# A change to a kernel

A Trainium2 kernel in Tile. Each change is traced through the code before it is run; then its result is given, and at the end why.

## The inputs

The reference program's inputs, by name, type and shape:

~~~text
x: float32 [16, 192, 64, 64]
L0_conv_m0: float32 [192, 3, 1]
L0_conv_m1: float32 [192, 3, 3]
L0_conv_m2: float32 [192, 3, 3]
L0_conv_m3: float32 [192, 1, 3]
L0_conv_b0: float32 [192, 3, 1]
L0_conv_b1: float32 [192, 3, 1]
L0_conv_b2: float32 [192, 3, 1]
L0_conv_b3: float32 [192, 1, 1]
L0_conv_f0: float32 [192, 3, 1]
L0_conv_f1: float32 [192, 3, 1]
L0_conv_f2: float32 [192, 3, 1]
L1_conv_W: float32 [192, 960]
L1_conv_b: float32 [192]
L2_conv_x_proj_weight: float32 [4, 38, 192]
L2_conv_dt_projs_weight: float32 [4, 192, 6]
L2_conv_dt_projs_bias: float32 [4, 192]
L2_conv_A_logs: float32 [768, 16]
L2_conv_Ds: float32 [768]
L3_conv_w3: float32 [192, 1, 3, 3]
L3_conv_w5: float32 [192, 1, 5, 5]
L3_conv_wh: float32 [192, 1, 1, 7]
L3_conv_wv: float32 [192, 1, 7, 1]
L3_conv_pw: float32 [192, 192]
L3_conv_gamma: float32 [192]
L3_conv_beta: float32 [192]
~~~

## The kernel

This version passes the check below. Parts that the changes do not touch are left out, as marked.

~~~python
from contextlib import ExitStack
import numpy as np
import concourse.bass as bass
import concourse.tile as tile
from concourse import mybir
from concourse.bass import ds
from concourse.masks import make_identity
from concourse._compat import with_exitstack
F32 = mybir.dt.float32
BF16 = mybir.dt.bfloat16
AF = mybir.ActivationFunctionType
ALU = mybir.AluOpType
AX = mybir.AxisListType
PSUM = bass.MemoryType.PSUM
DRAM = bass.MemoryType.DRAM
P = 128
C = 192
NT = 3
HW = 64
L = HW * HW
BLOCKS = [(0, 0), (1, 0), (0, 1), (1, 1), (2, 1), (1, 2), (2, 2)]
INTO = [[(n, ji) for n, (ji, jo) in enumerate(BLOCKS) if jo == j] for j in range(NT)]
NG = 6
GR = 96
K, N, R = 4, 16, 6
LC = 1024
# ... lines 27 to 37 stand in the diff
    def __getattr__(self, name):
        call = getattr(self._engine, name)
        def run(*args, **kw):
            return self._tc.keep_in_program_order(call(*args, **kw))
        return run
class _Engines:
    def __init__(self, tc, in_order):
        nc = tc.nc
        of = (lambda e: _InOrder(tc, e)) if in_order else (lambda e: e)
        self.pe, self.act, self.dve = of(nc.tensor), of(nc.scalar), of(nc.vector)
        self.gps, self.sp = of(nc.gpsimd), of(nc.sync)
# ... lines 49 to 67 left out
def conv_preact_kernel(ctx: ExitStack, tc: tile.TileContext, a: dict):
# ... lines 69 to 72 left out
    def row_tiles(ap):
        return ap.rearrange("(j p) l -> p j l", p=P)
    dram = ctx.enter_context(tc.tile_pool(name="dram", bufs=1, space=DRAM))
    x1_d = dram.tile([NT * P, L], F32, name="x1_d")
    S = HW + 6
    x3_d = dram.tile([npair, NT, P, S, S], F32, name="x3_d")
    z_d = dram.tile([npair, NT * P, L], F32, name="z_d")
# ... lines 80 to 83 left out
    const = ctx.enter_context(tc.tile_pool(name="const", bufs=1))
    ident = const.tile([P, P], F32, name="ident")
    make_identity(nc, ident)
    BP = 96
    pick = const.tile([BP, 2 * N], BF16, name="pick")
    pick_mix = const.tile([BP, N, 2, 64], BF16, name="pick_mix")
    for part in range(3):
        rows = slice(32 * part, 32 * part + 32)
        nc.vector.tensor_copy(pick[rows, :], ident[rows, rows])
    for half in range(2):
        nc.vector.tensor_copy(
            pick_mix[:, :, half, :],
            pick[:, N * half : N * half + N].unsqueeze(2).to_broadcast([BP, N, 64]),
        )
    def load(name, shape, pool=const):
        t = pool.tile(shape, F32, name="t_" + name, tag="t_" + name)
# ... lines 100 to 108 stand in the diff
    b1c = load("b1c", [P, NT])
    wc = const.tile([P, NT, 7, 7], F32, name="wc")
    one_c = const.tile([P, 1], F32, name="one_c")
# ... lines 112 to 118 stand in the diff
    bias1 = const.tile([GR, NG, 2], F32, name="bias1")
    bias2 = const.tile([GR, NG, 2], F32, name="bias2")
    bias3 = const.tile([P, NT, 2], F32, name="bias3")
# ... lines 122 to 129 stand in the diff
        rows = shape[0]
        e = pool.tile([P] + shape[1:], F32, name="sp_e", tag="sp_e")[:rows]
        w1 = pool.tile([P] + shape[1:], F32, name="sp_w", tag="sp_w")[:rows]
        ln = pool.tile([P] + shape[1:], F32, name="sp_l", tag="sp_l")[:rows]
        nc.scalar.activation(e, v, AF.Abs, bias=bias)
        nc.scalar.activation(o, v, AF.Relu, bias=bias)
        nc.scalar.activation(e, e, AF.Exp, scale=-1.0)
        nc.scalar.activation(ln, e, AF.Ln, bias=1.0)
        nc.vector.tensor_scalar(w1, e, 1.0, -1.0, ALU.add, ALU.add)
        nc.gpsimd.tensor_tensor(e, e, w1, ALU.subtract)
        nc.gpsimd.tensor_tensor(ln, ln, e, ALU.add)
        nc.gpsimd.tensor_tensor(o, o, ln, ALU.add)
    exp_and_ln()
    nc.scalar.activation(a_neg, a_neg, AF.Exp)
    nc.vector.tensor_scalar(a_neg, a_neg, -1.0, None, ALU.mult)
    with tc.tile_pool(name="prep", bufs=1) as prep, tc.tile_pool(
        name="prep_ps", bufs=2, space=PSUM
    ) as pps:
# ... lines 148 to 173 left out
        for i, (src, dst) in enumerate(((bias0, bias1), (bias1, bias2))):
# ... lines 175 to 197 left out
        for g in range(NG):
# ... lines 199 to 211 left out
            for o, n, m, b in ((0, GR, w2, 1), (GR, 32, w23, 1), (P + GR, 32, w3[:, g, :], 2)):
                nc.vector.tensor_scalar(wt[:, g, o : o + n], m, tf[:, b, g : g + 1], None, ALU.mult)
# ... lines 214 to 225 left out
        ):
            nc.vector.tensor_tensor(part, part, w, ALU.add)
        for j in range(NT):
            diag = prep.tile([P, PE_TAPS, P], F32, name="diag", tag="diag", bufs=2)
            for t, (ty, tx) in enumerate(TAPS[:PE_TAPS]):
                nc.gpsimd.tensor_scalar(
                    diag[:, t, :], ident, wc[:, j, ty, tx : tx + 1], None, ALU.mult
                )
            nc.sync.dma_start(out=diag_d[:, j, :, :], in_=diag)
    class Made:
        def __init__(self, n):
            def d(name, shape, dtype=F32):
# ... lines 238 to 250 stand in the diff
    inside = slice(3, 3 + HW)
    nc.gpsimd.memset(X, 0.0)
    def rows_of(at, n):
        return X[:, 3 + at // HW : 3 + (at + n) // HW, inside]
    def image(ap):
        return ap.rearrange("p (h w) -> p h w", w=HW)
    def columns(ap):
        return ap.rearrange("p (h w) -> p w h", w=HW)
    def normalise(eng, o, v, gm, rstd, j):
        eng.tensor_scalar(o, v, gm[:, j : j + 1], rstd[:, j : j + 1], ALU.subtract, ALU.mult)
    def on_scalar(E, o, v, less, rstd, j):
        E.act.activation(o, v, AF.Identity, bias=less[:, j : j + 1])
        E.act.activation(o, o, AF.Copy, scale=rstd[:, j : j + 1])
    class Banks:
        def __init__(self, pool, many):
            self._pool, self._turn, self._many = pool, 0, many
        def __call__(self, name, which=None):
# ... lines 268 to 274 stand in the diff
        d2 = stat.tile([P, NT], F32, name="d2", tag="d2")
        half = stat.tile([P, NT], F32, name="half", tag="half")
        aside = E.in_order
        small = E.gps if aside else E.dve
        small.memset(half, -0.5)
        for j in tiles:
            E.dve.bn_aggr(mv[:, j, :], st[:, j, :, :].rearrange("p c s -> p (c s)"))
        mean, d2, half, mv = mean[:, :m], d2[:, :m], half[:, :m], mv[:, :m, :]
        gm, rstd = gm[:, :m], rstd[:, :m]
        if aside:
            E.act.copy(mean, mv[:, :, 0])
        else:
            E.dve.tensor_copy(mean, mv[:, :, 0])
        def mean_of(src):
            s = ps("gn_sum")
            for jo in tiles:
                into = [x for x in INTO[jo] if x[1] in tiles]
                for n, (b, ji) in enumerate(into):
                    E.pe.matmul(
                        s[:, jo : jo + 1],
                        grp[:, b, :],
                        src[:, ji : ji + 1],
# ... lines 297 to 301 left out
        s = yield from mean_of(mean)
        if aside:
            E.act.activation(gm, s, AF.Copy, scale=1.0 / 6.0)
        else:
            E.dve.tensor_scalar(gm, s, 1.0 / 6.0, None, ALU.mult)
        small.tensor_tensor(d2, mean, gm, ALU.subtract)
        small.tensor_tensor(d2, d2, d2, ALU.mult)
        small.tensor_tensor(d2, d2, mv[:, :, 1], ALU.add)
        yield
        s = yield from mean_of(d2)
        if aside:
            E.act.activation(d2, s, AF.Copy, scale=1.0 / 6.0)
            E.gps.tensor_scalar(d2, d2, 1e-5, None, ALU.add)
# ... lines 315 to 323 stand in the diff
                got = {}
                def load(u):
                    if u < 4 * NT:
                        j, c = divmod(u, 4)
                        got[u] = pool.tile([P, 1024], F32, name="f0x")
                        E.sp.dma_start(
                            out=got[u], in_=row_tiles(x_in[i])[:, j, 1024 * c : 1024 * c + 1024]
# ... lines 331 to 333 left out
                for u in range(4 * NT):
                    yield
                    load(u + 2)
                    j, c = divmod(u, 4)
                    x = got.pop(u)
                    def stats(x=x, j=j, c=c):
                        for h in range(2):
                            E.dve.bn_stats(
                                sts[0][:, j, 2 * c + h, :], x[:, 512 * h : 512 * h + 512]
                            )
                    E.later(stats)
            yield
            yield from group_norm(E, sts[0], stat, ps, gms[0], rstds[0])
            yield
# ... lines 348 to 355 stand in the diff
    def layer0(i, E, ps, deep, st, gm, rstd):
        with tc.tile_pool(name="l0w", bufs=1) as w_, tc.tile_pool(name="l0x", bufs=3) as xk, tc.tile_pool(
            name="l0", bufs=2
        ) as wk, tc.tile_pool(name="l0t", bufs=1) as tk:
            less = w_.tile([P, NT], F32, name="less")
            E.act.activation(less, gm, AF.Copy, scale=-1.0)
            wm = w_.tile([P, NG, P + GR], F32, name="wms")
            wt = w_.tile([GR, NG, 2 * P], F32, name="wts")
            E.sp.dma_start(out=wm, in_=wm_d)
            E.sp.dma_start(out=wt, in_=wt_d)
            biases = (bias0, bias1, bias2)
            last = slice(GR, P)
            def stream(chunks, no):
                xs, xns, m0s, lus, tails = {}, {}, {}, {}, []
                def load(at):
                    if at < len(chunks):
                        ci = chunks[at]
                        j, c = divmod(ci, 8)
                        xs[ci] = xk.tile([P, 512], F32, name="l0_x", tag=f"l0_x{no}")
                        E.sp.dma_start(
                            out=xs[ci], in_=row_tiles(x_in[i])[:, j, 512 * c : 512 * c + 512]
                        )
                def norm(at):
                    if at < len(chunks):
                        ci = chunks[at]
                        xns[ci] = wk.tile([P, 512], F32, name="l0_xn", tag=f"l0_xn{no}")
                        on_scalar(E, xns[ci], xs[ci], less, rstd, ci // 8)
# ... lines 383 to 386 left out
                        m0s[u] = wk.tile([P, 2, 512], F32, name="m0", tag=f"m0{no}")
# ... lines 388 to 397 left out
                def add(o, w, v):
                    E.pe.matmul(o, w, v, start=False, stop=True, skip_group_check=True)
                def out(ci, q, p, s):
                    rows = slice(32 * q, 32 * q + 32)
                    E.act.activation(
# ... lines 403 to 405 left out
                        bias=bias3[rows, ci // 8, s : s + 1],
# ... lines 407 to 439 left out
                def first(u, s):
                    if u < len(units):
# ... lines 442 to 444 left out
                        tanh(v, v, 0, g, s, scale=sp0[:, g : g + 1])
                def close(before):
                    if before is not None:
                        ci, q, g, ba, t2 = before
                        for s in (1, 0):
                            add(ba[s], wt[:, g, P:], t2[:, s, :])
# ... lines 451 to 460 left out
                for s in range(2):
                    first(0, s)
                yield "l0"
                before = None
                for u, (ci, q) in enumerate(units):
# ... lines 466 to 468 left out
                    m0 = m0s.pop(u)
                    if q == 0:
                        lus[ci] = wk.tile([P, 2, 512], F32, name="lu", tag=f"lu{no}")
                    close(before)
                    x_rows(u + 1)
                    yield "l0"
# ... lines 475 to 481 stand in the diff
                    if q == 1:
                        norm(at + 1)
                    yield "l0"
                    for s in (1, 0):
                        advance()
                        E.pe.matmul(ba[s], wm[:, g, GR:], m0[:, s, :], start=True, stop=True)
                        add(ba[s], wt[:, g, :P], t1[:, s, :])
                        first(u + 1, s)
                        tanh(t2[:, s, :], ba[s][:GR], 2, g, s)
                        if q == 3 and s == 0:
                            load(at + 2)
                            xns.pop(ci)
                        yield "l0"
                    before = ci, q, g, ba, t2
# ... lines 496 to 500 left out
            streams = [stream(list(range(n, 8 * NT, 3)), n) for n in range(3)] if deep else [
                stream(list(range(8 * NT)), 0)
            ]
            while streams:
                kind = None
                for g in list(streams):
                    kind = next(g, streams)
                    if kind is streams:
                        streams.remove(g)
                if streams:
                    yield kind
# ... lines 512 to 518 stand in the diff
            xps, xrs, after = {}, {}, []
            def rows(c):
                return max(8 * c - 1, 0), min(8 * c + 9, HW)
            def load(c):
                if c < 8:
                    r0, r1 = rows(c)
                    xp = xps[c] = xk.tile([P, NT, 10, 66], F32, name="l1_xp")
                    E.gps.memset(xp[:, :, :, 0:1], 0.0)
                    E.gps.memset(xp[:, :, :, 65:66], 0.0)
                    if c == 0:
                        E.gps.memset(xp[:, :, 0, 1:65], 0.0)
                    if c == 7:
                        E.gps.memset(xp[:, :, 9, 1:65], 0.0)
                    for j in range(NT):
                        E.sp.dma_start(
                            out=xp[:, j, r0 - 8 * c + 1 : r1 - 8 * c + 1, 1:65],
                            in_=image(row_tiles(x1_d)[:, j, HW * r0 : HW * r1]),
                        )
            def load_r(c):
                if c < 8:
                    for j in range(NT):
                        xrs[c, j] = rk.tile([P, 512], F32, name="l1_xr")
                        E.sp.dma_start(
                            out=xrs[c, j], in_=row_tiles(x1_d)[:, j, 512 * c : 512 * c + 512]
                        )
            def norm(c, j):
                if c < 8:
                    r0, r1 = rows(c)
                    v = xps[c][:, j, r0 - 8 * c + 1 : r1 - 8 * c + 1, 1:65]
                    normalise(E.gps, v, v, gm, rstd, j)
            def done(c, jo, p):
                x = xrs.pop((c, jo))
                yield
                yield
                E.dve.scalar_tensor_tensor(x, p, b1c[:, jo : jo + 1], x, ALU.add, ALU.add)
                yield
                E.later(lambda: E.dve.bn_stats(st[:, jo, c, :], x))
                E.sp.dma_start(out=row_tiles(o.x2)[:, jo, 512 * c : 512 * c + 512], in_=x)
                yield
            def advance():
                for g in list(after):
                    if next(g, after) is after:
                        after.remove(g)
            load(0)
            load_r(0)
            yield
            for j in range(NT):
                norm(0, j)
                yield
            for c in range(8):
                at = 0
                for jo in range(NT):
                    p = ps("l1_p")
                    n, last = 0, 5 * len(INTO[jo]) - 1
                    for b, ji in INTO[jo]:
                        for s, (dy, dx) in enumerate(((0, 0), (0, 1), (0, -1), (1, 0), (-1, 0))):
                            E.pe.matmul(
                                p,
                                w1[:, b, s, :],
                                xps[c][:, ji, 1 + dy : 9 + dy, 1 + dx : 65 + dx],
                                start=(n == 0),
                                stop=(n == last),
                            )
                            n += 1
                            at += 1
                            if at == 4:
                                load(c + 1)
                            if at == 8:
                                load_r(c + 1)
                            if at in (15, 20, 25):
                                norm(c + 1, at // 5 - 3)
                            yield 0.57
                            advance()
                    after.append(done(c, jo, p))
            while after:
                yield
                advance()
            yield
    def project(o, E, ps):
        with tc.tile_pool(name="pjw", bufs=1) as w_, tc.tile_pool(name="pjx", bufs=3) as xk:
            less = w_.tile([P, NT], F32, name="less")
            E.act.activation(less, o.gm, AF.Copy, scale=-1.0)
            proj = w_.tile([P, NT, 2 * P + K * RD], F32, name="projs")
            E.sp.dma_start(out=proj, in_=a["proj"])
            xns = {}
            def load(c):
                if c < 8:
                    xns[c] = xk.tile([P, NT, 512], F32, name="pj_x")
                    for j in range(NT):
                        E.sp.dma_start(
                            out=xns[c][:, j, :],
                            in_=row_tiles(o.x2)[:, j, 512 * c : 512 * c + 512],
                        )
            after = []
            def norm(c, j):
                if c < 8:
                    on_scalar(E, xns[c][:, j, :], xns[c][:, j, :], less, o.rstd, j)
            def done(to, c, m, p):
                yield
# ... lines 618 to 624 stand in the diff
                    if next(g, after) is after:
                        after.remove(g)
            load(0)
            load(1)
# ... lines 629 to 633 left out
            for c in range(8):
                for at, (to, d0, m) in enumerate(
                    ((o.b, 0, P), (o.c, P, P), (o.dt, 2 * P, K * RD))
                ):
                    p = ps("pj_p")[:m]
                    for j in range(NT):
                        E.pe.matmul(
                            p, proj[:, j, d0 : d0 + m], xns[c][:, j, :], start=(j == 0), stop=(j == NT - 1)
# ... lines 642 to 645 left out
                    after.append(done(to, c, m, p))
                xns.pop(c)
                load(c + 2)
            while after:
                yield
                advance()
            yield
    def split(o, E):
# ... lines 654 to 660 stand in the diff
                    bts[m] = two.tile([P, LC], F32, name="bt")
                    E.sp.dma_start(out=bts[m][64:128, :], in_=o.b[64:128, LC * m : LC * m + LC])
            def load_dt(m):
                if m < NC_:
                    dts[m] = one.tile([2 * RD, LC], F32, name="dtn")
                    E.sp.dma_start(
                        out=dts[m].rearrange("p (h w) -> p h w", w=LC // HW),
                        in_=image(o.dt[: 2 * RD, :])[:, :, 16 * m : 16 * m + 16],
                    )
            load(0)
            load_dt(0)
            for _ in range(5):
                yield
            for m in range(NC_):
# ... lines 675 to 685 stand in the diff
                E.sp.dma_start(out=o.dtp[:, cs], in_=dt)
                load_dt(m + 1)
                for part in range(3):
                    h = one.tile([P, LC], BF16, name="part", tag=f"part{part}")
                    E.act.copy(h, bt)
                    if part < 2:
                        E.gps.tensor_tensor(bt, bt, h, ALU.subtract)
                    yield
                    for at, k in enumerate(ORDER):
                        E.sp.dma_start(
                            out=o.bp[k, 32 * part : 32 * part + 32, cs],
                            in_=h[32 * at : 32 * at + 32, :],
                        )
                yield
    def load_bp(sp, o, k, at):
# ... lines 701 to 706 stand in the diff
        for h in range(2):
            sp.dma_start(
                out=dt[32 * h : 32 * h + RD, :],
# ... lines 710 to 720 stand in the diff
    def load_first(o):
        k = ORDER[0]
# ... lines 723 to 753 stand in the diff
                    for m in range(NC_):
# ... lines 755 to 761 stand in the diff
                return v[:, at // HW : (at + n) // HW, :]
            def next_bp(t):
                if t < T:
                    j, k, at, first = todo[t]
                    bps[t] = load_bp(E.sp, o, k, at)
            def next_dt(t):
# ... lines 768 to 773 stand in the diff
                    E.sp.dma_start(out=xns[j], in_=row_tiles(o.x2)[:, j, :])
            less = p3.tile([P, NT], F32, name="less")
            E.act.activation(less, o.gm, AF.Copy, scale=-1.0)
            def norm_xn(j, part):
# ... lines 778 to 792 stand in the diff
                    1: ((0, slice(0, 64)), (1, slice(64, P))),
# ... lines 794 to 808 stand in the diff
                made[t] = delta, du
            def decay(s):
                t, n = divmod(s, N)
                j, k, at, first = todo[t]
                dA = dAs[s] = da.tile([P, LC], F32, name="dA")
                E.table(TANH)
                E.act.activation(dA, made[t][0], AF.Exp, scale=a_neg[:, k, j, n : n + 1])
            def spread(s):
                t, n = divmod(s, N)
                j, k, at, first = todo[t]
                pbt = pbs[s] = pb.tile([P, LC], F32, name="pbt")
                w = [
                    pick[:, n : n + 1].to_broadcast([BP, P]),
                    pick_mix[:, n, :, :].rearrange("p a b -> p (a b)"),
                    pick[:, N + n : N + n + 1].to_broadcast([BP, P]),
                ][j]
                for c in range(LC // 512):
                    cs = slice(512 * c, 512 * c + 512)
                    E.pe.matmul(pbt[:, cs], w, bps[t][:, cs], start=True, stop=True)
            def product(s):
                E.dve.tensor_tensor(pbs[s], made[s // N][1], pbs[s], ALU.mult)
            def scan(s):
                t, n = divmod(s, N)
# ... lines 832 to 882 stand in the diff
                elif k == 3:
                    of = [(ident, lambda: Xt[:, at : at + 512])]
                elif k == 2:
# ... lines 886 to 892 stand in the diff
                    E.later(lambda h=h: E.dve.bn_stats(st3[:, j, h, :], rows_of(512 * h, 512)))
# ... lines 894 to 906 stand in the diff
            gstep = iter(())
            gm0, rstd0, less0 = (p3.tile([P, NT], F32, name=f"first{n}") for n in range(3))
            def first_norm():
                yield from group_norm(E, st3, p3, ps, gm0, rstd0, range(2))
                E.act.activation(less0[:, 0:1], gm0[:, 0:1], AF.Copy, scale=-1.0)
            gn0 = first_norm()
# ... lines 913 to 930 stand in the diff
                    decay(s + 3)
                if s + 2 < total:
# ... lines 933 to 957 stand in the diff
                    E.between()
            E.between()
            for _ in gn0:
                pass
            return less0, rstd0
    def layer3(i, st3, less0, rstd0, o_next):
        E = _Engines(tc, False)
        with tc.tile_pool(name="l3s", bufs=1) as stat, tc.tile_pool(name="l3z", bufs=2) as zk, tc.tile_pool(
            name="l3w", bufs=1
        ) as w_, tc.tile_pool(name="l3", bufs=2) as wk, tc.tile_pool(name="l3gap", bufs=1) as gap, tc.tile_pool(
            name="l3x", bufs=1
# ... lines 969 to 977 stand in the diff
            for r in range(0, HW, 16):
                v = xps[0][:, 3 + r : 19 + r, inside]
                on_scalar(E, v, v, less0, rstd0, 0)
            pw = load("pw", [P, len(BLOCKS), P], w_)
            loaded = load_first(o_next) if o_next is not None else None
            gm = stat.tile([P, NT], F32, name="gm")
            rstd = stat.tile([P, NT], F32, name="rstd")
            banks = lambda name: pz.tile([P, 512], F32, name=name, tag="ps")
            for _ in group_norm(E, st3, stat, banks, gm, rstd):
                pass
            for j in range(1, NT):
                v = xps[j][:, inside, inside]
                normalise(nc.vector, v, v, gm, rstd, j)
            zst = stat.tile([P, NT, 8, 6], F32, name="zst")
            def window(j, c, rows, tap):
                return xps[j][:, c + tap[0] : c + tap[0] + rows, tap[1] : tap[1] + HW]
# ... lines 994 to 996 left out
            begun = None
            for c in range(4):
                if c == 2 and o_next is not None:
                    begun = begin(o_next, loaded, lambda: pt.tile([P, 1024], F32, name="l3_p"))
                ys = []
                for j in range(NT):
                    g = wk.tile([P, 1024], F32, name="l3_g")
                    for tap in TAPS[PE_TAPS:own]:
                        first = tap is TAPS[PE_TAPS]
                        m = g if first else wk.tile([P, 1024], F32, name="l3_m", bufs=3)
                        nc.scalar.activation(
                            image(m), window(j, 16 * c, 16, tap), AF.Copy, scale=factor(j, tap)
# ... lines 1009 to 1011 left out
                    ps = pt.tile([P, 1024], F32, name="l3_p")
                    for h in range(2):
                        cs = slice(512 * h, 512 * h + 512)
# ... lines 1015 to 1022 left out
                    for half in range(2):
                        for r in range(2):
                            rows = slice(64 * r, 64 * r + 64)
                            h = (half + r) % 2
                            cs = slice(512 * h, 512 * h + 512)
# ... lines 1028 to 1041 left out
                for jo in range(NT):
                    z = zk.tile([P, 1024], F32, name="z")
                    for h in range(2):
                        ps = pz.tile([P, 512], F32, name="zp", tag="ps")
# ... lines 1046 to 1063 left out
    def pair(i, q, more, begun):
        with tc.tile_pool(name="st3", bufs=1) as p3:
            st3 = p3.tile([P, NT, 8, 6], F32, name="st3")
            nxt = None if more is None else (more, sets[1 - q])
            first = scans(i, sets[q], p3, st3, begun, nxt)
            return layer3(i, st3, *first, None if more is None else sets[1 - q])
    with tc.tile_pool(name="f_ps", bufs=1, space=PSUM) as ps:
        for _ in front(0, sets[0], _Engines(tc, False), Banks(ps, 8), True):
            pass
    with tc.tile_pool(name="b_ps", bufs=1, space=PSUM) as ps:
        begun = begin(sets[0], load_first(sets[0]), lambda: ps.tile([P, LC], F32, name="b_v"))
    for i in range(npair):
        begun = pair(i, i % 2, i + 1 if i + 1 < npair else None, begun)
    with tc.tile_pool(name="fin", bufs=1) as fin, tc.tile_pool(
        name="fin_ps", bufs=1, space=PSUM
    ) as fps:
        same = load("same", [P, NT, NT, P], fin)
# ... lines 1081 to 1089 left out
        scale = fin.tile([P, NT], F32, name="scale")
# ... lines 1091 to 1093 left out
        def over_images(src):
            nc.vector.tensor_reduce(acc, src.rearrange("p i j -> p j i"), AX.X, ALU.add)
            ps = fps.tile([P, NT], F32, name="over", tag="over")
# ... lines 1097 to 1106 left out
        ps = over_images(zs[:, :, :, 0])
# ... lines 1108 to 1113 left out
        ps = over_images(dev)
# ... lines 1115 to 1119 left out
        with tc.tile_pool(name="last", bufs=3) as lp:
# ... lines 1121 to 1145 left out
def _layout(v):
# ... lines 1147 to 1174 left out
    for b in range(2):
        of = slice(b * C, (b + 1) * C)
# ... lines 1177 to 1198 left out
    same = (row[:, None] == row[None, :]).astype(f).reshape(NT, P, NT, P)
# ... lines 1200 to 1218 left out
~~~

## The check

Each version is built for the chip and then run in the instruction-level simulator with its race detector on. The run must end, and the outputs must be finite and agree with the reference within bounds. A version can fail by a data race, a semaphore race, a deadlock, NaN or inf, wrong values, a read of memory that it has not written, or a refusal by the build. The simulator fills memory that was never written with NaN and refuses most reads of bytes that still belong to an earlier tile. Tile gives a tile its slot at its first write; tiles of one tag take their slots in the order in which the code first writes them, while other ready work may be reordered; a deadlock over slots is found when the kernel is built. The race detector takes semaphore waits and drains, with what follows from them, as order. Queue order serves between TensorE's matmuls and transposes, except in the row-tile case below; on another engine it does not order a compute instruction's write after an earlier compute instruction's read, whatever the distance. It also counts as data races, when nothing orders them, two engines on one PSUM bank and 32-partition quadrant, reads included; two matmuls from different row tiles of one tiling mode into one bank and quadrant; and two Pool instructions in which different Q7 cores both read or both write the same 16 partitions, the cores being counted from each operand's start partition. A wait on an engine's compute instruction covers its earlier compute instructions. Most reads of SBUF or PSUM bytes last written under another tensor's name are refused, padding included.

## Change 1, to the kernel above

~~~diff
--- before.py
+++ after.py
@@ -27,11 +27,11 @@
 NC_ = L // LC
 ORDER = (1, 3, 0, 2)
 RD = 2 * R
-LATE = 4
+SUM = 6
 TAPS = [(3, 0), (3, 6), (0, 3), (6, 3)] + [(y, x) for y in range(1, 6) for x in range(1, 6)]
 PE_TAPS = 8
 GP_TAPS = 8
-GAP = 25
+GAP = 17
 class _InOrder:
     def __init__(self, tc, engine):
         self._tc, self._engine = tc, engine
@@ -100,9 +100,6 @@
         nc.sync.dma_start(out=t, in_=a[name])
         return t
     grp = load("grp", [P, len(BLOCKS), P])
-    dtw = const.tile([32 + RD, K, NT, P], F32, name="t_dtw")
-    for r in (0, 32):
-        nc.sync.dma_start(out=dtw[r : r + RD], in_=a["dtw"])
     dtb = load("dtb", [P, K, NT])
     a_neg = load("alog", [P, K, NT, N])
     dsk = load("dsk", [P, K, NT])
@@ -112,7 +109,6 @@
     minus_c = const.tile([P, 1], F32, name="minus_c")
     nc.vector.memset(one_c, 1.0)
     nc.vector.memset(minus_c, -1.0)
-    skip = const.tile([P, NT, P], F32, name="skip")
     tf = const.tile([GR, 3, NG], F32, name="tf")
     sp0 = const.tile([GR, NG], F32, name="sp0")
     bias0 = const.tile([GR, NG, 2], F32, name="bias0")
@@ -122,8 +118,6 @@
     nc.vector.tensor_tensor(dsk[:, 0, :], dsk[:, 0, :], dsk[:, 1, :], ALU.add)
     nc.vector.tensor_tensor(dsk[:, 2, :], dsk[:, 2, :], dsk[:, 3, :], ALU.add)
     nc.vector.tensor_tensor(dsk[:, 0, :], dsk[:, 0, :], dsk[:, 2, :], ALU.add)
-    for j in range(NT):
-        nc.vector.tensor_scalar(skip[:, j, :], ident, dsk[:, 0, j : j + 1], None, ALU.mult)
     def exp_and_ln():
         tc.keep_in_program_order(nc.scalar.preload_act_table_set("natural_log_exp_and_others"))
     def softplus(o, v, pool, shape, bias=0.0):
@@ -238,13 +232,14 @@
                 return dram.tile(shape, dtype, name=f"{name}{n}")
             self.x2 = d("x2_d", [NT * P, L])
             self.b = d("b_d", [P, L])
-            self.c = d("c_d", [P, L])
+            self.c = d("c_d", [NC_, P, LC])
             self.dt = d("dt_d", [K * RD, L])
             self.bp = d("bp_d", [K, BP, L], BF16)
-            self.cp = d("cp_d", [2 * 2 * N, L])
+            self.cp = d("cp_d", [NC_, 2 * 2 * N, LC])
             self.dtp = d("dtp_d", [2 * RD, L])
             self.gm = const.tile([P, NT], F32, name=f"gm{n}")
             self.rstd = const.tile([P, NT], F32, name=f"rstd{n}")
+            self.std = const.tile([P, NT], F32, name=f"std{n}")
     sets = [Made(n) for n in range(2)]
     over = ctx.enter_context(tc.tile_pool(name="over", bufs=1))
     X = over.tile([P, S, S], F32, name="X")
@@ -268,7 +263,7 @@
             if which is None:
                 which = self._turn = (self._turn + 1) % self._many
             return self._pool.tile([P, 512], F32, name=name, tag=f"ps{which}")
-    def group_norm(E, st, stat, ps, gm, rstd, tiles=range(NT)):
+    def group_norm(E, st, stat, ps, gm, rstd, tiles=range(NT), std=None):
         m = len(tiles)
         mv = stat.tile([P, NT, 2], F32, name="mv", tag="mv")
         mean = stat.tile([P, NT], F32, name="mean", tag="mean")
@@ -315,9 +310,11 @@
         else:
             E.dve.tensor_scalar(d2, s, 1.0 / 6.0, 1e-5, ALU.mult, ALU.add)
         E.gps.tensor_tensor(rstd, d2, half, ALU.pow)
+        if std is not None:
+            E.gps.tensor_tensor(std, d2, rstd, ALU.mult)
     def front(i, o, E, ps, deep):
         with tc.tile_pool(name="f_st", bufs=1) as stat:
-            sts = [stat.tile([P, NT, 8, 6], F32, name=f"fst{n}") for n in range(3)]
+            sts = [stat.tile([P, NT, 8, 6], F32, name=f"fst{n}") for n in range(2)]
             gms = [stat.tile([P, NT], F32, name=f"fgm{n}") for n in range(2)]
             rstds = [stat.tile([P, NT], F32, name=f"frstd{n}") for n in range(2)]
             with tc.tile_pool(name="f0", bufs=3) as pool:
@@ -348,8 +345,8 @@
             yield from layer0(i, E, ps, deep, sts[1], gms[0], rstds[0])
             yield from group_norm(E, sts[1], stat, ps, gms[1], rstds[1])
             yield
-            yield from layer1(o, E, ps, deep, sts[2], gms[1], rstds[1])
-            yield from group_norm(E, sts[2], stat, ps, o.gm, o.rstd)
+            yield from layer1(o, E, ps, deep, sts[0], gms[1], rstds[1])
+            yield from group_norm(E, sts[0], stat, ps, o.gm, o.rstd, std=o.std)
             yield
             yield from project(o, E, ps)
             yield from split(o, E)
@@ -475,7 +472,7 @@
                     advance()
                     ba = [ps(f"p{s}", 2 * no + s) for s in range(2)]
                     t1 = tk.tile([GR, 2, 512], F32, name="t1", tag=f"t1{no}")
-                    t2 = tk.tile([GR, 2, 512], F32, name="t2", tag=f"t2{no}")
+                    t2 = m0[:GR]
                     for s in (1, 0):
                         E.pe.matmul(ba[s][:GR], wm[:, g, :GR], m0[:, s, :], start=True, stop=True)
                         tanh(t1[:, s, :], ba[s][:GR], 1, g, s)
@@ -512,7 +509,7 @@
             yield
     def layer1(o, E, ps, deep, st, gm, rstd):
         with tc.tile_pool(name="l1w", bufs=1) as w_, tc.tile_pool(name="l1x", bufs=2) as xk, tc.tile_pool(
-            name="l1r", bufs=6
+            name="l1r", bufs=5
         ) as rk:
             w1 = w_.tile([P, len(BLOCKS), 5, P], F32, name="w1s")
             E.sp.dma_start(out=w1, in_=a["w1"])
@@ -618,7 +615,10 @@
                 yield
                 r = xk.tile([P, 512], F32, name="pj_r", tag="pj_r")[:m]
                 E.act.copy(r, p)
-                E.sp.dma_start(out=to[:, 512 * c : 512 * c + 512], in_=r)
+                cs = slice(512 * (c % 2), 512 * (c % 2) + 512)
+                E.sp.dma_start(
+                    out=to[c // 2, :, cs] if to is o.c else to[:, 512 * c : 512 * c + 512], in_=r
+                )
                 yield
             def advance():
                 for g in list(after):
@@ -654,7 +654,10 @@
         with tc.tile_pool(name="sp1", bufs=1) as one, tc.tile_pool(name="sp2", bufs=2) as two:
             nat = one.tile([P, L], F32, name="nat")
             E.sp.dma_start(out=nat[0:64, :], in_=o.b[0:64, :])
-            E.sp.dma_start(out=nat[64:128, :], in_=o.c[0:64, :])
+            E.sp.dma_start(
+                out=nat[64:128, :].rearrange("p (m l) -> p m l", l=LC),
+                in_=o.c[:, 0:64, :].rearrange("m p l -> p m l"),
+            )
             bts, dts = {}, {}
             def load(m):
                 if m < NC_:
@@ -675,11 +678,11 @@
                 load(m + 1)
                 cs = slice(LC * m, LC * m + LC)
                 bt = bts.pop(m)
-                ct = two.tile([P, LC], F32, name="ct")
+                ct = one.tile([P, LC], F32, name="ct")
                 for rows, to in ((slice(0, 64), bt), (slice(64, 128), ct)):
                     E.act.copy(image(to[rows, :]), columns(nat[rows, :])[:, 16 * m : 16 * m + 16, :])
                     yield
-                E.sp.dma_start(out=o.cp[:, cs], in_=ct[64:128, :])
+                E.sp.dma_start(out=o.cp[m], in_=ct[64:128, :])
                 dt = one.tile([2 * RD, LC], F32, name="dtt")
                 E.act.copy(image(dt), dts.pop(m).rearrange("p (h w) -> p w h", w=LC // HW))
                 yield
@@ -701,6 +704,11 @@
         bp = over.tile([BP, LC], BF16, name="bp", tag="bp", bufs=2)
         sp.dma_start(out=bp, in_=o.bp[k, :, at : at + LC])
         return bp
+    def load_dtw(sp, k, j):
+        w = over.tile([32 + RD, P], F32, name="dtw", tag="dtw", bufs=2)
+        for r in (0, 32):
+            sp.dma_start(out=w[r : r + RD, :], in_=a["dtw"][:, k, j, :])
+        return w
     def load_dt(sp, o, k, at):
         dt = over.tile([32 + RD, 512], F32, name="dt")
         src, r = (o.dtp, RD * (k // 2)) if k % 2 else (o.dt, RD * (2 + k // 2))
@@ -710,11 +718,11 @@
                 in_=src[r : r + RD, at + 512 * h : at + 512 * h + 512],
             )
         return dt
-    def make_delta(E, v, delta, dt, k, j):
+    def make_delta(E, v, delta, dt, w, k, j):
         for h in range(2):
             rows = slice(32 * h, 32 * h + RD)
             E.pe.matmul(
-                v[:, 512 * h : 512 * h + 512], dtw[rows, k, j, :], dt[rows, :], start=True, stop=True
+                v[:, 512 * h : 512 * h + 512], w[rows, :], dt[rows, :], start=True, stop=True
             )
         E.table(SOFTPLUS)
         E.act.activation(delta, v, AF.Softplus, bias=dtb[:, k, j : j + 1])
@@ -723,31 +731,33 @@
         xn = over.tile([P, L], F32, name="xn")
         nc.sync.dma_start(out=xn, in_=row_tiles(o.x2)[:, 0, :])
         dt = load_dt(nc.sync, o, k, 0)
-        return xn, load_bp(nc.sync, o, k, 0), dt
+        return xn, load_bp(nc.sync, o, k, 0), dt, load_dtw(nc.sync, k, 0)
     def begin(o, loaded, psum):
         E = _Engines(tc, False)
         k = ORDER[0]
-        xn, bp, dt = loaded
+        xn, bp, dt, w = loaded
         normalise(nc.vector, xn, xn, o.gm, o.rstd, 0)
         delta = over.tile([P, LC], F32, name="delta", tag="delta", bufs=2)
-        make_delta(E, psum(), delta, dt, k, 0)
+        make_delta(E, psum(), delta, dt, w, k, 0)
         du = over.tile([P, LC], F32, name="du", tag="du", bufs=2)
         nc.gpsimd.tensor_tensor(image(du), image(delta), columns(xn)[:, : LC // HW, :], ALU.mult)
-        return xn, bp, delta, du
+        return xn, bp, w, delta, du
     def scans(i, o, p3, st3, begun, nxt):
         E = _Engines(tc, True)
         with ExitStack() as es:
             def pool(name, bufs, **kw):
                 return es.enter_context(tc.tile_pool(name=name, bufs=bufs, **kw))
             one = pool("l2one", 1)
-            hp = pool("l2h", 8)
+            hp = pool("l2h", 5)
             da = pool("l2a", 3)
-            cp = pool("l2c", 4)
+            cp = pool("l2c", 3)
             sp_ = pool("l2s", 3)
             pb = pool("l2_pb", 2, space=PSUM)
             py = pool("l2_py", 1, space=PSUM)
             ps = Banks(pool("l2_ps", 1, space=PSUM), 2)
             Xt = one.tile([P, L], F32, name="Xt")
+            skip = one.tile([P, NT, P], F32, name="skip")
+            gain = one.tile([P, NT], F32, name="gain")
             todo = []
             for j in range(NT):
                 for k in ORDER:
@@ -755,7 +765,7 @@
                         todo.append((j, k, (m if k < 2 else NC_ - 1 - m) * LC, m == 0))
             T = len(todo)
             total = T * N
-            xns, xcs, state, bps, dts, made, ysum = {}, {}, {}, {}, {}, {}, {}
+            xns, dtws, state, bps, dts, made, ysum = {}, {}, {}, {}, {}, {}, {}
             cbs, dAs, pbs, hs = {}, {}, {}, {}
             def seq(t, k, at, n):
                 v = image(t) if k % 2 == 0 else columns(t)
@@ -768,6 +778,8 @@
                 if t < T:
                     j, k, at, first = todo[t]
                     dts[t] = load_dt(E.sp, o, k, at)
+                    if first:
+                        dtws[j, k] = load_dtw(E.sp, k, j)
             def load_xn(j):
                 if j < NT:
                     xns[j] = over.tile([P, L], F32, name="xn")
@@ -778,15 +790,10 @@
                 if j < NT:
                     v = xns[j][:, LC * part : LC * part + LC]
                     on_scalar(E, v, v, less, o.rstd, j)
-            def load_xc(t):
-                if t < T and todo[t][1] == 0:
-                    j, k, at, first = todo[t]
-                    xcs[t] = one.tile([P, LC], F32, name="xc")
-                    E.sp.dma_start(out=xcs[t], in_=row_tiles(o.x2)[:, j, at : at + LC])
-            def load_c(s):
-                t, n = divmod(s, N)
+            def load_c(u):
+                t, n = divmod(2 * u, N)
                 j, k, at, first = todo[t]
-                cb = cbs[s] = cp.tile([P, LC], F32, name="cb")
+                cb = cbs[u] = cp.tile([P, 2 * LC], F32, name="cb")
                 src, row = (o.c, 64 + 16 * k) if k % 2 == 0 else (o.cp, 16 * (k - 1))
                 for b, rows in {
                     0: ((0, slice(0, P)),),
@@ -794,15 +801,15 @@
                     2: ((1, slice(0, P)),),
                 }[j]:
                     r = row + N * b + n
+                    two = src[at // LC, r : r + 2, :].rearrange("r l -> (r l)").unsqueeze(0)
                     E.sp.dma_start(
-                        out=cb[rows, :],
-                        in_=src[r : r + 1, at : at + LC].to_broadcast([rows.stop - rows.start, LC]),
+                        out=cb[rows, :], in_=two.to_broadcast([rows.stop - rows.start, 2 * LC])
                     )
             def step_rest(t):
                 j, k, at, first = todo[t]
                 v = py.tile([P, LC], F32, name="v", tag="ysum")
                 delta = over.tile([P, LC], F32, name="delta", tag="delta", bufs=2)
-                make_delta(E, v, delta, dts.pop(t), k, j)
+                make_delta(E, v, delta, dts.pop(t), dtws[j, k], k, j)
                 yield
                 du = over.tile([P, LC], F32, name="du", tag="du", bufs=2)
                 E.gps.tensor_tensor(image(du), image(delta), seq(xns[j], k, at, LC), ALU.mult)
@@ -832,51 +839,67 @@
                 j, k, at, first = todo[t]
                 if (j, k) not in state:
                     state[j, k] = sp_.tile([P, N], F32, name="state")
-                dA, pbt, cb = dAs.pop(s), pbs.pop(s), cbs.pop(s)
+                dA, pbt = dAs.pop(s), pbs.pop(s)
                 back = k >= 2
                 flip = slice(None, None, -1) if back else slice(None)
-                h = hs[s] = hp.tile([P, LC], F32, name="h")
+                u, of = divmod(s, 2)
+                if of == 0:
+                    hs[u] = hp.tile([P, 2 * LC], F32, name="h")
+                h = hs[u][:, LC * of : LC * of + LC]
                 v = state[j, k][:, n : n + 1]
                 E.dve.tensor_tensor_scan(
                     h[:, flip], dA[:, flip], pbt[:, flip], 0.0 if first else v, ALU.mult, ALU.add
                 )
                 E.act.copy(v, h[:, 0:1] if back else h[:, LC - 1 : LC])
-                E.gps.tensor_tensor(h, h, cb, ALU.mult)
-                if n % 4 == 1:
-                    E.gps.dma_start(out=h, in_=hs[s - 1], accum_op=ALU.add)
+                if of:
+                    E.gps.tensor_tensor(hs[u], hs[u], cbs.pop(u), ALU.mult)
+                    if u % 2:
+                        E.gps.dma_start(out=hs[u], in_=hs[u - 1], accum_op=ALU.add)
             def add_up(s):
-                t, n = divmod(s, N)
-                if s < 0:
-                    return
-                j, k, at, first = todo[t]
-                if n % 4 == 0:
+                turn = (s - SUM - 3) % 4
+                if turn < 2:
+                    t, n = divmod(s - SUM - turn, N)
+                    if t < 0:
+                        return
+                    u = (s - SUM - turn) // 2
+                    if n == 3 and turn == 0:
+                        ysum[t] = py.tile([P, LC], F32, name="ysum", tag="ysum")
                     for c in range(LC // 512):
-                        for w, v in images(t, n // 4 - 1, 512 * c):
-                            E.pe.matmul(
-                                ysum[t][:, 512 * c : 512 * c + 512], w, v, start=False, stop=False
-                            )
-                    return
-                h = hs.pop(s)
-                if n % 4 == 1:
-                    hs.pop(s - 1)
-                if n == 1:
-                    ysum[t] = py.tile([P, LC], F32, name="ysum", tag="ysum")
-                for c in range(LC // 512):
-                    cs = slice(512 * c, 512 * c + 512)
-                    E.pe.matmul(
-                        ysum[t][:, cs], ident, h[:, cs], start=(n == 1), stop=(n == N - 1)
-                    )
-                if n == N - 1:
-                    if k % 2:
-                        E.act.copy(Xt[:, at : at + LC], ysum.pop(t))
-                    else:
-                        E.act.copy(rows_of(at, LC), image(ysum.pop(t)))
+                        cs = slice(512 * c, 512 * c + 512)
+                        E.pe.matmul(
+                            ysum[t][:, cs],
+                            ident,
+                            hs[u][:, LC * turn + 512 * c : LC * turn + 512 * c + 512],
+                            start=(n == 3 and turn == 0),
+                            stop=(n == N - 1 and turn == 1),
+                        )
+                    if turn:
+                        hs.pop(u)
+                        hs.pop(u - 1)
+                        if n == N - 1:
+                            j, k, at, first = todo[t]
+                            if k % 2:
+                                E.act.copy(Xt[:, at : at + LC], ysum.pop(t))
+                            elif k == 0:
+                                E.act.activation(
+                                    rows_of(at, LC),
+                                    image(ysum.pop(t)),
+                                    AF.Identity,
+                                    bias=o.gm[:, j : j + 1],
+                                )
+                            else:
+                                E.act.copy(rows_of(at, LC), image(ysum.pop(t)))
+                else:
+                    t, n = divmod(s - SUM - turn, N)
+                    if t >= 0 and n in (3, 7):
+                        c = 512 * (turn - 2)
+                        for w, v in images(t, n // 4, c):
+                            E.pe.matmul(ysum[t][:, c : c + 512], w, v, start=False, stop=False)
             def images(t, which, c):
                 j, k, at, first = todo[t]
                 at += c
                 if k == 0:
                     of = [
-                        (ident, lambda: xcs[t][:, c : c + 512]),
                         (skip[:, j, :], lambda: xns[j][:, at : at + 512]),
                         (ident, lambda: columns(Xt)[:, at // HW : at // HW + 8, :]),
                     ]
@@ -886,7 +909,7 @@
                     of = [(ident, lambda: rows_of(at, 512))]
                 else:
                     of = []
-                return [(w, v()) for w, v in of[which : which + 1]] if which >= 0 else []
+                return [(w, v()) for w, v in of[which : which + 1]]
             def finish(j, c):
                 yield
                 for h in range(2 * c, 2 * c + 2):
@@ -894,13 +917,16 @@
                     yield
                 r0, r1 = (0 if c == 0 else 3 + 16 * c), (S if c == NC_ - 1 else 19 + 16 * c)
                 E.sp.dma_start(out=x3_d[i, j][:, r0:r1, :], in_=X[:, r0:r1, :])
-            xns[0], bps[0], *made[0] = begun
+            xns[0], bps[0], dtws[0, ORDER[0]], *made[0] = begun
             next_dt(1)
             for s in range(3):
                 decay(s)
+            load_c(0)
             for s in range(2):
-                load_c(s)
                 spread(s)
+            E.gps.tensor_tensor(gain, dsk[:, 0, :], o.std, ALU.add)
+            for j in range(NT):
+                E.act.activation(skip[:, j, :], ident, AF.Copy, scale=gain[:, j : j + 1])
             fr = front(*nxt, E, ps, False) if nxt is not None else iter(())
             credit = 0
             fin = iter(())
@@ -913,18 +939,16 @@
             for s in range(total):
                 t, n = divmod(s, N)
                 j, k, at, first = todo[t]
-                if s + 2 < total:
-                    load_c(s + 2)
+                if s % 2 == 0 and s + 2 < total:
+                    load_c(s // 2 + 1)
                 if n == 2:
                     next_bp(t + 1)
-                if n == 4:
+                if n == 8:
                     next_dt(t + 2)
-                if n == 11:
-                    load_xc(t + 1)
                 product(s)
                 E.between()
                 scan(s)
-                if n == 4:
+                if n == 7:
                     gstep = step_rest(t + 1) if t + 1 < T else iter(())
                     next(gstep, None)
                 if s + 3 < total:
@@ -933,25 +957,25 @@
                     spread(s + 2)
                 if (t + 2) % (K * NC_) == 0 and n == 14:
                     load_xn(j + 1)
-                if (t + 1) % (K * NC_) == 0 and 5 <= n < 5 + NC_:
-                    norm_xn(j + 1, n - 5)
-                if n > 4:
+                if (t + 1) % (K * NC_) == 0 and n in (4, 5, 8, 9):
+                    norm_xn(j + 1, (4, 5, 8, 9).index(n))
+                if n > 7:
                     next(fin, None)
                 if t == T - 1 and n > 2:
                     next(gn0, None)
-                if n == 3:
-                    add_up(s - LATE)
-                    if s >= LATE and todo[t - 1][1] == ORDER[-1]:
+                if n == 6:
+                    add_up(s)
+                    if t and todo[t - 1][1] == ORDER[-1]:
                         fin = finish(todo[t - 1][0], todo[t - 1][2] // LC)
-                elif n == 10:
+                elif n == 11:
                     next(gstep, None)
-                credit = min(credit, 0) + (n != 5)
+                credit = min(credit, 0) + (n != 8)
                 while credit > 0.01:
                     cost = next(fr, None)
                     credit -= cost if isinstance(cost, float) else 1
-                if n != 3:
-                    add_up(s - LATE)
-            for s in range(total - LATE, total):
+                if n != 6:
+                    add_up(s)
+            for s in range(total, total + SUM + 1):
                 add_up(s)
             for g in (finish(NT - 1, todo[-1][2] // LC), fr):
                 for _ in g:
@@ -969,9 +993,10 @@
         ) as xk, tc.tile_pool(name="l3_pt", bufs=2, space=PSUM) as pt, tc.tile_pool(
             name="l3_pz", bufs=4, space=PSUM
         ) as pz:
+            xp1 = gap.tile([P, S, S], F32, name="xp1")
             gap.tile([P, GAP * 256], F32, name="gap")
             diag = xk.tile([P, NT, PE_TAPS, P], F32, name="diag")
-            xps = [xk.tile([P, S, S], F32, name=f"xp{j}") for j in range(NT - 1)] + [X]
+            xps = [xk.tile([P, S, S], F32, name="xp0"), xp1, X]
             nc.sync.dma_start(out=xps[0], in_=x3_d[i, 0])
             nc.sync.dma_start(out=diag, in_=diag_d)
             nc.sync.dma_start(out=xps[1], in_=x3_d[i, 1])
~~~

### Trace

1. The hunks, in order.
   - Constants: `LATE = 4` becomes `SUM = 6`; `GAP` goes from 25 to 17.
   - The const tiles `dtw` and `skip` go.
   - DRAM `c` and `cp` become chunk-major, `[NC_, P, LC]` and `[NC_, 64, LC]`; `o.std` is new.
   - `group_norm` gets `std`; `fst` falls from three tiles to two and layer 1 reuses `sts[0]`.
   - `t2` becomes `m0[:GR]`.
   - Pool `l1r` goes from 6 to 5 buffers.
   - `project` and `split` follow the new DRAM shapes; `ct` moves to a one-buffer pool.
   - `load_dtw` uses tag `dtw`, 2 buffers; `make_delta` takes `w`.
   - `scans`: `h` and `cb` become `[P, 2*LC]` with 5 and 3 buffers; `xc` is dropped; `skip` and `gain` are made per pair.
   - `add_up` is rewritten over a four-step turn, and step numbers in the loop move.
   - `layer3`: `xp1` moves to the gap pool.

2. `std`: `E.gps.tensor_tensor(std, d2, rstd, ALU.mult)` with d2 = var + 1e-5 and rstd = d2^-0.5 gives sqrt(var + eps). All operands are SBUF, so Pool may take them. Then x2 = gm + std·xn, which replaces the `xc` image: `gain = dsk + std` carries the second part, and `bias=o.gm` at k == 0 the first. With ORDER (1, 3, 0, 2), k == 2 adds on `rows_of`, so gm enters once per pixel. The values agree.

3. `t2 = m0[:GR]`: does the tanh overwrite m0 too early? `E.pe.matmul(ba[s], wm[:, g, GR:], m0[:, s, :]...)` comes before `tanh(t2[:, s, :], ba[s][:GR], ...)`, which reads that matmul's bank, and only half s is overwritten. `close(before)` reads the old m0 before `x_rows(u + 1)`, so two slots suffice for u and u+1, if the unseen body of `x_rows` makes m0 as its printed line suggests. Closed by those orders.

4. `sts[0]` for layer 1: its earlier content is read by the first `group_norm`, issued before layer 0. It is the same tile, so the write after read is tracked. It closes.

5. `l1r` at 5: how many `l1_xr` tiles live at once? `load_r(c)` makes three, and `load_r(c + 1)` runs when `at == 8`. BLOCKS gives INTO[0] two blocks, (0,0) and (1,0), so jo = 0 has 10 matmuls. Thus `at == 8` falls inside jo = 0, before `after.append(done(c, 0, p))`.
   - c = 0: `load_r(0)` makes tiles 0, 1, 2. At the eighth matmul `load_r(1)` makes 3, 4, 5. Tiles 3 and 4 take the two free slots. Tile 5 needs a slot, and tiles 0 to 4 are all still held, since no `done` has been created.
   - c = 1: tile 8 needs the slot of tile 3, which is (1, 0), also unfinished. The same holds for each c up to 6.
   - With 6 buffers tile 3(c+1)+2 needed 3(c-1)+2. Its store is issued at the fourth `next` of `done`, and seven `advance` calls precede the eighth matmul of the next chunk. So six was exactly enough.

6. Can tile 0 be released while tile 5 waits? Tile 0 is read by the `scalar_tensor_tensor`, by `bn_stats`, and last by `E.sp.dma_start(out=row_tiles(o.x2)[:, jo, ...], in_=x)`. The load of tile 5 is also on `E.sp`. Two modes exist.
   - The first front uses `_Engines(tc, False)`. Nothing pins the order there, so the later store may be scheduled ahead of the waiting load. This may come through.
   - In `scans`, `E = _Engines(tc, True)` and `fr = front(*nxt, E, ps, False)`. `self.sp = of(nc.sync)` sends every call through `keep_in_program_order`. The store of tile 0 then stands behind the load of tile 5 on SP, and that load waits for the slot which only the store's completion frees. This is a cycle.

7. Does the in-order front run at all? It needs `nxt` not None, thus npair at least 2. The setting of npair is left out, but `sets` holds two and `pair` alternates them with `more`, so it is expected. The body of `keep_in_program_order` is left out too; its name and the `in_order` flag give the reading above. The loads sit in one queue with the `cb` loads, so everything behind would also wait.

8. `h` slots: `hs[u]` is first written at s = 2u. For odd v the last matmul on `hs[v]` is at s = 2v + 8, which for v = u − 5 is 2u − 2. Even ones end at the accumulating DMA at 2v + 3. Five suffice. `cb[u]`, written at s = 2u − 2, takes the slot of `cb[u-3]`, read at 2u − 5.

9. `add_up`: s = 9 gives turn 0, n = 3, u = 1, and starts `ysum[0]` in both banks; s = 10 gives turn 1; s = 11 and 12 are the steps for image 0, s = 15 and 16 those for image 1 (k == 1 has none); s = 22 has n = 15, turn 1, stop. The last call, s = total + 6, reaches total − 1. `ysum` is copied out at 16(t+1) + 6, before `v` takes the shared slot at n = 7, and the next ysum starts at n = 9. It closes.

10. `dtw`: the load for t = 8 is issued at t = 6, n = 8; its slot was last read for t = 3. Rows 0:12 and 32:44 alone are written and read. `dt` is read at n = 7 and reloaded at n = 8. `norm_xn` ends at n = 9, ahead of `du` at n = 11. In `load_c` rows r and r+1 of a chunk are contiguous, 2·LC elements. All close.

11. Weighing: arithmetic, rows and the other slots hold. The `l1r` pool is one slot short for an in-order SP queue, on every schedule of the overlapped front, and a slot cycle is found when the kernel is built. The forecast is a deadlock over `l1_xr`.

Verdict before the run: it deadlocks (chance of passing: 6 in 100).

### Result

The version deadlocked.

~~~text
DeadlockException: Deadlock detected!
Tile l1_xr_13349 (needed by I-13350, InstDMACopy from kernel.py::41) is waiting for a slot of tag 'l1_xr' (without tag= or offset=, a tile's tag is its name) of pool 'l1r' (bufs=5); all of that tag's slots are held by l1_xr_13234, l1_xr_13236, l1_xr_13238, l1_xr_13345, l1_xr_13347.
Tile pbt_13502 (needed by I-13503, InstMatmult from kernel.py::41) is waiting for a slot of tag 'pbt' (without tag= or offset=, a tile's tag is its name) of pool 'l2_pb' (bufs=2); all of that tag's slots are held by pbt_13473, pbt_13488.
If the tiles on a line above must be live at the same time, raise bufs= for their tag or give some of them another tag.
  line 1240, in kernel: with tile.TileContext(nc) as tc:
~~~

## Trying a fix

Step 5 found this fault, and step 6 its cycle: `l1_xr_13349` is the third tile of `load_r(c + 1)`. Tiles 13234 to 13347 fill the five slots, and I-13350 precedes the freeing store on SP. The `pbt` line likely follows. The repair loads later; restoring six would undo the saving.

~~~diff
--- before.py
+++ after.py
@@ -581,5 +581,5 @@
                             if at == 4:
                                 load(c + 1)
-                            if at == 8:
+                            if at == 18:
                                 load_r(c + 1)
                             if at in (15, 20, 25):
~~~

`done(c, 0)` is appended after matmul 10 and issues its store in the advance after matmul 14. At 18 only tiles 1 and 2 of chunk c remain unfinished, so three new tiles make five; the margin of four matmuls equals the old one. Seventeen matmuls remain before the next chunk needs them, and no space is added. The risk is a second fault in the rewritten scans, since the build ended before any simulation. Chance of passing: 73 in 100.

The patched version passed the check.

The run confirms that the deadlock is gone and that the stopped build hid no second fault that this check finds, though the patched version was not run on a chip. The patch cures the fault: seven `advance` calls again precede the load, and the five buffers stay. It gives up part of the prefetch distance, since all three tiles are loaded ten matmuls later. The seventeen matmuls of the try are those left in the chunk; the first read of a new tile, the `scalar_tensor_tensor` of `done(c + 1, 0, p)`, comes after thirteen more. By the same count, delaying only the third tile's load to 18 would also avoid the cycle, but that was not run.

## Why change 1 failed

The deciding rule, from the code and the build: in program order on one engine, a tile's first write cannot wait for a slot that a later instruction of that engine frees. Before the change the sixth buffer protected these lines: both chunks' three tiles could be held at once, so no load at `at == 8` needed a slot of the chunk in progress.

On a chip. The build stops while the instructions are being ordered, so no program exists and nothing reaches a chip.

The trace in hindsight. Steps 5 and 6 decided it, and their count and cycle hold. Step 6 calls the store the last reader of tile 0; the body of `E.later` is left out and may issue `bn_stats` after the store, but the slot needs the store's completion either way. Step 7 rested on the left-out npair and the left-out body of `keep_in_program_order`. The message's kernel.py::41, inside `_InOrder`, shows that the overlapped front was built, so npair is at least 2. That body stays unseen, though the deadlock fits the reading given. Step 3 rested on the left-out body of `x_rows`, and the pass of the patched version, which keeps `t2 = m0[:GR]`, agrees with it. That the first, unpinned front comes through was left open in step 6. The message names no fault there, but the patch moved that front's load as well, so five buffers with the load at 8 were not tested on it alone. The slot counts of steps 8 to 10 first came through a whole build with the patched version, which passed.

To carry over. When a change cuts a pool's bufs, count the tiles live at each first write, and check whether every slot that the write could take is freed only by an instruction that stands behind that write on an engine kept in program order, or that waits, directly or through other engines, for one that does.
